# A change to a kernel

A Trainium2 kernel in raw Bass. Each change is traced through the code before it is run; then its result is given, and at the end why.

## The inputs

From the reference program:

~~~python
kernel_name = 'mk_decoder_postln_d1_seqx_r8_faa8b7'
~~~

The reference program's inputs, by name, type and shape:

~~~text
x: float32 [8, 256, 128]
ctx_1024: float32 [8, 256, 128]
L0_attn_ln_w: float32 [128]
L0_attn_ln_b: float32 [128]
L0_attn_W_in: float32 [128, 580]
L0_attn_dt_bias: float32 [4]
L0_attn_A_log: float32 [4]
L0_attn_D: float32 [4]
L0_attn_rms_w: float32 [256]
L0_attn_W_out: float32 [256, 128]
L0_xattn_Wq: float32 [128, 128]
L0_xattn_bq: float32 [128]
L0_xattn_Wk: float32 [128, 128]
L0_xattn_bk: float32 [128]
L0_xattn_Wv: float32 [128, 128]
L0_xattn_bv: float32 [128]
L0_xattn_Wo: float32 [128, 128]
L0_xattn_bo: float32 [128]
L0_ffn_gate_kernel: float32 [128, 8]
L0_ffn_w0: float32 [8, 128, 512]
L0_ffn_w1: float32 [8, 128, 512]
L0_ffn_wo: float32 [8, 512, 128]
~~~

## The kernel

This version passes the check below. Parts that the changes do not touch are left out, as marked.

~~~python
from contextlib import ExitStack
import itertools
import numpy as np
import concourse.bass as bass
from concourse import mybir
F32 = mybir.dt.float32
F32R = mybir.dt.float32r
I32 = mybir.dt.int32
U32 = mybir.dt.uint32
BF16 = mybir.dt.bfloat16
ACT = mybir.ActivationFunctionType
ALU = mybir.AluOpType
AX_X = mybir.AxisListType.X
P = 128
B = 8
S = 256
D = 128
NT = B * S // P
TPS = S // P
# ... lines 20 to 26 left out
AH = 16
# ... lines 28 to 32 left out
PAIRS_B = AH // 2
NPAIR = PAIRS_B * B
# ... lines 35 to 43 left out
PAIRS = T * TOPK
FULL_BATCHES = (5, 7)
FULL_TILES = [-(-(b * S * TOPK - NE * (P - 1)) // P) for b in FULL_BATCHES]
LAST_PART = len(FULL_BATCHES)
PART_BATCHES = (*FULL_BATCHES, B)
TILE_GROUPS = [slice(t, u) for t, u in zip([0, *FULL_TILES], [*FULL_TILES, SLOT_TILES])]
ROW, ROW_CODE, ROW_WEIGHT = D + 2, D, D + 1
EXPERT_ROWS = T + P
SLOT_ROWS = P + NE * EXPERT_ROWS
W_HEAD, W_REST, W_OUT, W_ALL = 0, 2 * FF, 4 * FF, 6 * FF
W_RING = NT * D // FF
PIECES = 3 * NE
XG, AHEAD = 8, 4
LAST_ADDED = SLOT_TILES - 3
XT, TURNED_AHEAD, DOWN_LAG, HS = 3, 2, 3, 3
SCALE = 1.0 / float(np.sqrt(np.float32(HD)))
LEADS_IN = 33
FIRST_TILES, FIRST_PACE, PACE = 7, 3, 4
GROUP = 4
TURNED_SUMS = 2
END_TILES, END_BY_ACT = (0, 2, 6, 10, 14, 16), 12
END_LAST = len(END_TILES) - 2
LAGS = (('load_queries', 12), ('query', 11), ('turn_x1', 10), ('mix_norm', 9), ('mix_residual', 7), ('mix_project', 7), ('turn_mixed', 6))
TILE_LAGS = (('mix_square', 5), ('mix', 3), ('mix_matrix', 0), ('mix_exps', -1), ('scale_inputs', -5), ('mask_decays', -3), ('load_sums', -10))
# ... lines 68 to 75 stand in the diff
    return [slice(e - w, e) for e, w in zip(ends, widths)], ends[-1]
(IDENT, W_IN, LN_W, LN_B, DT_BIAS), N_FIRST = columns(P, DIN, 1, 1, NH)
(W_K, W_V, B_Q, B_K, B_V), N_KV = columns(D, D, 1, 1, D)
(ROPE_CS, W_O_MIX, A_LOG), N_MIX = columns(2 * TPS * 2 * ROPE, 2 * D, NH)
(CAUSAL, BELOW, ABOVE, EXPERT_OFFSET, W_Q, W_O, B_O, D_SKIP, RMS_W, GATE, MASK, CODES, SPARE, IOTA, ROW_BASE, FULL_BASE), N_REST = columns(
    P, P, P, 1, D, D, D, NH, 2, NE, NE, B * TOPK * TPS, SLOT_TILES, SLOT_TILES, 1, 1)
Y_RING = 6
class Queue:
    def __init__(self, engine):
        self.engine, self.reached = engine, {}
    def wait_ge(self, sem, value):
        if self.reached.get(id(sem), 0) < value:
            self.engine.wait_ge(sem, value)
            self.reached[id(sem)] = value
class Own:
    def __init__(self, queue, sem):
        self.queue, self.sem, self.n = queue, sem, 0
    def step(self, instruction):
        instruction.then_inc(self.sem, 1)
        self.n += 1
    def settle(self):
        self.queue.wait_ge(self.sem, self.n)
class Bank:
    def __init__(self, queue):
        self.queue, self.sem, self.value = queue, None, 0
    def freed_at(self, sem, value):
        self.sem, self.value = sem, value
# ... lines 103 to 108 stand in the diff
    for stage, lag in LAGS:
        for b in range(B):
            if n == tile_step(TPS * b + TPS - 1) + lag:
                yield stage, b
                if stage == "query":
                    yield "load_keys", b
    for stage, lag in TILE_LAGS:
        for t in range(NT):
            if n == tile_step(t) + lag:
                yield stage, t
def after_attention(n):
    for (stage, lag), sooner in zip(AFTER, SOONER):
        for b in range(B):
            if n == PAIRS_B * (b + 1) + 1 + (sooner if b >= SOON_FROM else lag):
                yield from stage(b)
def whole(name):
    return lambda b: ((name, b),)
def half(name, part):
    return lambda b: ((name, b, part),)
READY = ("rank_chosen", "gate_top", "turn_heads", "out_project", "divide")
AFTER = (
    (lambda b: (("rank_chosen", b), ("place_chosen", b)), 15),
    (whole("gate_top"), 9),
    (whole("choose"), 10),
# ... lines 133 to 143 left out
COUNTED = PAIRS_B * FULL_BATCHES[0] + 1 + 15
END_HALVES = {
    0: (("silu_table",), ("weigh", NPAIR // 2 - 1, 0), ("split_x2", B - 2)),
    1: (("weigh", NPAIR // 2 - 1, 1), ("evacuate", B - 1, 1)),
# ... lines 148 to 205 left out
def tiles_step(n):
# ... lines 207 to 209 left out
    if n == NPAIR - 4:
        for i in range(AHEAD):
            yield "load_tile", i
    if n == NPAIR - 2:
# ... lines 214 to 216 left out
def middle_order():
    piece = 0
    for n in range(FIRST_STEP, NPAIR):
        quad, odd = divmod(n, 2)
        exps = n if 0 <= n < NPAIR else None
        maxima = n + LEAD if 0 <= n + LEAD < NPAIR else None
        if exps is not None or maxima is not None:
            yield "scores", exps, maxima
        if exps is not None:
            yield "exps", exps
        if maxima is not None:
            yield "maxima", maxima
        for stage, lag in (("split_maxima", SPLIT_LAG), ("maxima_out", ROWS_LAG)):
            b, late = divmod(n + LEAD + 1 - lag, PAIRS_B)
            if not late and 1 <= b <= B:
                yield stage, b - 1
        yield from (stage for stage in after_attention(n) if stage[0] in READY)
        weighed = quad - 1
        if 0 <= weighed < NPAIR // 2:
            yield "weigh", weighed, odd
            if odd and weighed % GR == GR // 2 - 1:
                yield "evacuate", weighed // GR, 0
        yield from (stage for stage in after_attention(n) if stage[0] not in READY)
        yield from mixer_step(n)
        if n == LAST_MIXER + 4:
            for i in range(W_RING):
                yield "load_weights", i
        elif n >= LAST_MIXER + 6 and piece < PIECES:
            yield "split_weights", piece
            if W_RING <= piece + 2 < PIECES:
                yield "load_weights", piece + 2
            piece += 1
        yield from tiles_step(n)
        if UNREAD_FROM <= n < 4 and n != 2 or n >= ALL_MAXIMA - 1:
# ... lines 251 to 258 stand in the diff
            yield "clear_rows", h - CLEAR_FROM
        yield from half_tile
HALF_SET, ZO_SET, E_SET, ZEROS_SET, VALS_ONES, ROUTE_CONSTS, W_OUT_SET = 1, 3, 4, 5, 6, 10, 12
ONE_SET, SP_IN, DT_READY, A_READY, AV_ZERO = 1, 2, 3, 4, 5
SP_EXP, SP_LN, NEG_A_EXP, CS_SET, DEC_SET = 1, 2, 3, 4, 7
SUMS_MM, CS_T = 1, 2
USED, SELECTED, ADDRESSED = 6, 7, 8
RANKED, ADDRESSES = 5, 6
SIGNALS = (
    "consts_g steps_pe steps_v steps_a own_v "
    "var own_g rstd xn xn_t hT proj_mm proj dts rot ctx_t cT kv_mm split_hi split_lo valsb "
    "bc_t bcT score_mm score diff fall xdt skip xdec decay mat state_mm state off_mm "
    "y_mm y_sum y_gated sq yT_t yT rms_in rms out_mm r1 ln1_var ln1_in ln1 x1 x1_t x1T "
    "q_mm max_mm nmax nm_split nm_t nm_out exp_mm probs av_mm av_lo av_hi heads_t o_norm o_t oT wo_mm "
    "r2 ln2_var ln2_in ln2 x2 x2_t x2T rows_x2 gate_mm logit ge topped chosen rank_mm counted w_hi w_lo "
    "xg_t xT_hi xT_lo up_mm sil hid turn_mm hsT_hi hsT_lo down_mm y_half y_add y_x2 y_last "
    "end_var end_in end_scaled end_ln out_act out_dve"
).split()
ARRIVALS = (
    "rows0 rows1 rows2 rows3 ctx_g0 ctx_g1 w_first w_kv w_rest init_dram cs_out cs0 cs1 cs2 cs3 kw0 kw1 kr0 kr1 kr2 kr3 qw0 qw1 "
    "qr0 qr1 qr2 qr3 mr0 mr1 mr2 mr3 e0 e1 e2 e3 slots0 slots1 g0 g1 g2 g3 g4 g5 g6 g7 "
    "y_out0 y_out1 y_out2 y_out3 y_out4 y_out5 out_done"
).split()
def build(nc, A, out):
    ctx = ExitStack()
    with ctx:
        def sb(name, shape, dt=F32):
            return ctx.enter_context(nc.sbuf_tensor(name, shape, dt))
        psum = ctx.enter_context(nc.psum_tensor("banks", [P, 8, BANK], F32))
        def bank(n, k=1):
# ... lines 289 to 291 left out
        TE, V, C, G = nc.tensor, nc.vector, nc.scalar, nc.gpsimd
        EXPS, MAXIMA, AV, MISC, Y_SUMS, MIX = bank(0, 2), bank(2, 2), bank(4), bank(5), bank(6), bank(7)
        first, kv, rest = sb("first", [P, N_FIRST]), sb("kv", [P, N_KV]), sb("rest", [P, N_REST])
        ident, w_in, dt_bias = first[:, IDENT], first[:, W_IN], first[:, DT_BIAS]
        wk, wv, bv = kv[:, W_K], kv[:, W_V], kv[:, B_V]
        causal, after, before = rest[:, CAUSAL], rest[:, BELOW], rest[:, ABOVE]
# ... lines 298 to 437 left out
        def maxima_of(n):
            return bank(6, 2) if second_slot(n) else MAXIMA
# ... lines 440 to 451 left out
        def tile_ready(i):
            return 3 * sum(i >= n for n in FULL_TILES) + ADDRESSED
# ... lines 454 to 461 left out
        def sync_program():
# ... lines 463 to 468 left out
            SY.dma_start(mix_params[:, :], A["mix"]).then_inc(a["w_rest"], 16)
# ... lines 470 to 485 left out
                SY.dma_start(k_dram[b, :, 1, :], rest).then_inc(a[f"kw{slot}"], 16)
            def query(b):
                slot = b % 2
                head, rest = (split_qk[:, slot, i, :].bitcast(F32) for i in range(2))
                q.wait_ge(s["split_hi"], B + b + 1)
                q.wait_ge(s["split_lo"], B + b + 1)
                SY.dma_start(q_dram[b, :, 0:2, :], head.unsqueeze(1).to_broadcast([P, 2, S])).then_inc(a[f"qw{slot}"], 16)
                SY.dma_start(q_dram[b, :, 2, :], rest).then_inc(a[f"qw{slot}"], 16)
            def load_keys(b):
                r = b % RING
                q.wait_ge(a[f"kw{b % 2}"], 32 * (b // 2 + 1))
                q.wait_ge(a["init_dram"], INIT)
                q.wait_ge(s["exp_mm"], PAIRS_B * (b - RING + 1))
                for j in range(GJ):
                    src = k_dram[b, 32 * j:32 * j + 32].rearrange("(r d) c q -> (d c) r q", r=GR)
                    SY.dma_start(keys[32 * j:32 * j + 32, r, :, :].bitcast(F32), src).then_inc(a[f"kr{r}"], 16)
            def load_queries(b):
                r = b % RING
                q.wait_ge(a[f"qw{b % 2}"], 32 * (b // 2 + 1))
                q.wait_ge(a["init_dram"], INIT)
                q.wait_ge(s["exp_mm"], PAIRS_B * (b - RING + 1))
                for j in range(GJ):
                    src = q_dram[b, 32 * j:32 * j + 32].rearrange("(r d) c q -> (d c) r q", r=GR)
                    SY.dma_start(queries[32 * j:32 * j + 32, r, :, :].bitcast(F32), src).then_inc(a[f"qr{r}"], 16)
# ... lines 510 to 516 stand in the diff
                SY.dma_start(cs_dram, cs_rows[:, :]).then_inc(a["cs_out"], 16)
            def load_sums(t):
                if t < TURNED_SUMS:
                    return
                q.wait_ge(a["cs_out"], 16)
                q.wait_ge(s["decay"], t - 3)
                src = cs_dram[NH * t:NH * (t + 1)].rearrange("(o h) l -> o (h l)", o=1).to_broadcast([P, NH * P])
                SY.dma_start(cs_wide[:, t % 4].rearrange("p h l -> p (h l)"), src).then_inc(a[f"cs{t % 4}"], 16)
            def clear_rows(e):
                q.wait_ge(s["steps_v"], 3 * LAST_PART + USED)
                at = SY.value_load(clear_at[0:1, e:e + 1], min_val=0, max_val=SLOT_ROWS - P)
                SY.dma_start(slots_dram[bass.ds(at, P), :], zeros[:, :]).then_inc(a["init_dram"], 16)
            def load_tile(i):
                q.wait_ge(s["steps_v"], tile_ready(i))
                for r in range(2):
                    batches = range(r, PART_BATCHES[sum(i >= n for n in FULL_TILES)], 2)
                    q.wait_ge(a[f"slots{r}"], 16 * len(batches) * TOPK * TPS)
                q.wait_ge(a["init_dram"], INIT + 16 * NE * (i >= FULL_TILES[-1]))
                q.wait_ge(s["exp_mm"], PAIRS_B * (FULL_BATCHES[0] + 1))
                q.wait_ge(s["y_x2"], i - XG + 1)
                at = SY.value_load(tile_at[0:1, 1, i:i + 1], min_val=0, max_val=SLOT_ROWS - P)
                SY.dma_start(xg[:, i % XG, :], slots_dram[bass.ds(at, P), :]).then_inc(a[f"g{i % XG}"], 16)
            def load_weights(n):
                e, i = divmod(n, 3)
# ... lines 541 to 551 left out
            stages = dict(keys_values=keys_values, query=query, load_keys=load_keys, load_queries=load_queries,
# ... lines 553 to 566 left out
        def tensor_program():
            q = Queue(nc.tensor)
            misc, mix_bank = Bank(q), Bank(q)
            misc.freed_at(s["fall"], TURNED_SUMS)
            def turn_normed(t):
# ... lines 572 to 575 left out
                TE.transpose(bank(slot)[:, 0:P], xn[:, t, :], ident).then_inc(s["xn_t"], 1)
# ... lines 577 to 584 left out
            def turn_context(b):
                q.wait_ge(a[f"ctx_g{b // 4}"], 16)
                q.wait_ge(s["valsb"], TPS * b)
                for k in range(TPS):
                    m = TE.transpose(bank(6)[:, k * P:(k + 1) * P], ctx_in[:, TPS * b + k, :], ident)
# ... lines 590 to 600 left out
            def turn_bc(g):
# ... lines 602 to 604 left out
                for i in range(2):
                    m = TE.transpose(bank(g)[:, i * P:(i + 1) * P],
                                     rot[:, i, GROUP * g:GROUP * (g + 1), :].rearrange("p t n -> p (t n)"), ident)
                m.then_inc(s["bc_t"], 1)
            def unread(k, n=S):
                q.wait_ge(s["proj"], NT)
                q.wait_ge(s["dts"], NT)
                for _ in range(k):
                    TE.matmul(bank(5)[:, 0:n], ident, w_in[:, 0:n], start=True, stop=True)
            def sums():
                q.wait_ge(s["steps_v"], A_READY)
                q.wait_ge(s["valsb"], NT)
                q.wait_ge(s["split_lo"], B)
                a_flat = a_raw[:, :, :].rearrange("p t h -> p (t h)")
                TE.matmul(bank(6)[0:NT * NH, 0:P], a_flat, causal, start=True, stop=True)
                TE.matmul(bank(7)[:, 0:NT * NH], after, a_flat, start=True, stop=True).then_inc(s["steps_pe"], 1)
                unread(1, P)
                q.wait_ge(s["steps_a"], CS_SET)
                TE.transpose(bank(6)[:, P:P + NT * NH], cs_rows[:, :], ident[0:NT * NH, 0:NT * NH]).then_inc(s["steps_pe"], 1)
                unread(1, P)
                q.wait_ge(s["steps_a"], CS_SET + 2)
                for t in range(TURNED_SUMS):
                    for h in range(NH):
                        m = TE.transpose(sums_turned(t)[:, h * P:(h + 1) * P], cs[:, t, h:h + 1].to_broadcast([P, P]), ident)
                    m.then_inc(s["steps_pe"], 1)
            def unread_step(n):
                if n < 0:
                    q.wait_ge(s["score"], GROUP)
                    for _ in range(1 + (n >= -9)):
# ... lines 634 to 652 stand in the diff
                    at, g = in_group(t)
                    m = TE.matmul(bank(t % GROUP)[:, g * P:(g + 1) * P], bcT[at, g, 0, :], bcT[at, g, 1, :],
                                  start=True, stop=True, tile_position=(at.start, 0))
                m.then_inc(s["score_mm"], 1)
            def mix_matrix(t):
                b, k = divmod(t, TPS)
                if k == 0:
                    at, _ = in_group(t + 1)
                    q.wait_ge(s["steps_a"], DEC_SET)
                    q.wait_ge(s["xdec"], b + 1)
                    mix_bank.wait()
                    TE.matmul(MIX[at, 0:DI], rot[:, 0, t, :], xdec[:, b % 2].rearrange("p h c -> p (h c)"),
                              start=True, stop=True, tile_position=(0, at.start)).then_inc(s["state_mm"], 1)
                    mix_bank.freed_at(s["state"], b + 1)
            def mix(t):
                b, k = divmod(t, TPS)
                r, ring = t % 3, t % 4
                q.wait_ge(s["y_sum"], t)
                q.wait_ge(s["steps_a"], DEC_SET)
                if k == 1:
                    at, g = in_group(t)
                    q.wait_ge(s["state"], b + 1)
                    TE.matmul(Y_SUMS[:, DI:2 * DI], bcT[at, g, 1, :], state[at, :], start=True, stop=True,
                              tile_position=(at.start, 0)).then_inc(s["off_mm"], 1)
# ... lines 677 to 683 left out
            def turn_mixed(b):
# ... lines 685 to 687 left out
                mix_bank.wait()
                for k in range(TPS):
                    for c in range(2):
                        m = TE.transpose(MIX[:, (2 * k + c) * P:(2 * k + c + 1) * P], y[:, bb, k, c * P:(c + 1) * P], ident)
                m.then_inc(s["yT_t"], 1)
                mix_bank.freed_at(s["yT"], b + 1)
            def mix_project(b):
                q.wait_ge(s["yT"], b + 1)
                q.wait_ge(s["consts_g"], W_OUT_SET)
                mix_bank.wait()
                for k in range(TPS):
                    for c in range(2):
                        m = TE.matmul(MIX[:, k * D:(k + 1) * D], yT[:, k, c, :], w_out[:, c, :], start=c == 0, stop=c == 1)
                m.then_inc(s["out_mm"], 1)
                mix_bank.freed_at(s["r1"], TPS * (b + 1))
            def turn_x1(b):
                q.wait_ge(s["x1"], TPS * b + 2)
                mix_bank.wait()
                for k in range(TPS):
                    m = TE.transpose(MIX[:, k * P:(k + 1) * P], x1[:, TPS * b + k, :], ident)
                m.then_inc(s["x1_t"], 1)
                mix_bank.freed_at(s["x1T"], b + 1)
            def query(b):
                mix_bank.wait()
                q.wait_ge(s["x1T"], b + 1)
                TE.matmul(MIX[:, S:2 * S], wq[:, :], x1T[:, :], start=True, stop=True).then_inc(s["q_mm"], 1)
                mix_bank.freed_at(s["split_lo"], B + b + 1)
            def maximum(n, k, i):
                b, pr = divmod(n, PAIRS_B)
                ring, (r, half) = b % RING, divmod(pr, 2)
                j = 2 * half + i
                rows_j = slice(32 * j, 32 * j + 32)
                return TE.matmul(maxima_of(n)[:, i * BANK + k * S:i * BANK + (k + 1) * S],
                                 queries[rows_j, ring, r, k * P:(k + 1) * P], keys[rows_j, ring, r, :],
                                 start=True, stop=True, tile_position=(32 * j, 0))
            def exponent(n, k, i):
                b, pr = divmod(n, PAIRS_B)
                ring, (r, half) = b % RING, divmod(pr, 2)
                j = 2 * half + i
                rows_j = slice(32 * j, 32 * j + 32)
                return TE.matmul(EXPS[:, i * BANK + k * S:i * BANK + (k + 1) * S],
                                 keys[rows_j, ring, r, k * P:(k + 1) * P], queries[rows_j, ring, r, :],
                                 start=True, stop=True, tile_position=(32 * j, 0))
            def scores(n, later):
                if later is not None:
                    b = later // PAIRS_B
# ... lines 734 to 740 stand in the diff
                    q.wait_ge(s["score"], GROUP)
                if n is not None:
# ... lines 743 to 748 stand in the diff
                        if n is not None:
# ... lines 750 to 759 stand in the diff
                for k in range(TPS):
                    m = TE.transpose(MISC[0:2 * AH, k * P:(k + 1) * P],
                                     nm_parts[:, k].rearrange("p j i r -> p (j i r)").bitcast(F32), ident)
                m.then_inc(s["nm_t"], 1)
                misc.freed_at(s["nm_out"], b + 1)
            def weigh(quad, k):
                b, r = divmod(quad, GR)
                if k == 0:
                    q.wait_ge(s["probs"], 2 * quad + 2)
                    q.wait_ge(s["steps_v"], AV_ZERO)
                    q.wait_ge(s["av_lo"], (quad // 2 + 1) // 2)
                    q.wait_ge(s["av_hi"], quad // 2 // 2)
                for j in range(GJ):
                    m = TE.matmul(AV[32 * j:32 * j + HD + 1, r % 2 * S:(r % 2 + 1) * S],
                                  vals[:, TPS * b + k, GR * j + r, :], probs(2 * quad + j // 2)[:, j % 2, k, :],
                                  start=k == 0, stop=k == 1, tile_position=(0, 32 * j))
                if k == 1:
                    m.then_inc(s["av_mm"], 1)
            def divide(b, half):
                q.wait_ge(s["av_lo"], b + 1)
                q.wait_ge(s["av_hi"], b + 1)
                misc.wait()
                for g in range(4):
                    m = TE.transpose(MISC[:, g * P:(g + 1) * P], avT[:, g * S + half * P:g * S + (half + 1) * P], ident)
                m.then_inc(s["heads_t"], 1)
                misc.freed_at(s["o_norm"], TPS * b + half + 1)
            def turn_heads(b):
                q.wait_ge(s["o_norm"], TPS * b + 2)
                misc.wait()
                for k in range(TPS):
                    m = TE.transpose(MISC[:, k * P:(k + 1) * P], o_sb[:, k, :], ident)
                m.then_inc(s["o_t"], 1)
                misc.freed_at(s["oT"], b + 1)
            def out_project(b):
                misc.wait()
# ... lines 795 to 802 left out
            def split_x2(b):
                misc.wait()
# ... lines 805 to 807 left out
                for k in range(TPS):
                    m = TE.transpose(MISC[:, k * P:(k + 1) * P], x2[:, TPS * b + k, :], ident)
                m.then_inc(s["x2_t"], 1)
                misc.freed_at(s["x2T"], b + 1)
            def gate_top(b):
                misc.wait()
                q.wait_ge(s["x2T"], b + 1)
                for k in range(TPS):
                    for rows in COLUMN_HALVES:
                        m = TE.matmul(MISC[rows, k * NE:(k + 1) * NE], x2T[:, k * P + rows.start:k * P + rows.stop], gate[:, :],
                                      start=True, stop=True, tile_position=(0, rows.start))
                m.then_inc(s["gate_mm"], 1)
                misc.freed_at(s["logit"], b + 1)
            def rank_chosen(b):
                q.wait_ge(s["chosen"], b + 1)
                q.wait_ge(s["consts_g"], ROUTE_CONSTS)
                misc.wait()
                for t in range(TPS):
                    for u in range(t):
                        TE.matmul(MISC[:, t * NE:(t + 1) * NE], ones_b[:, :], chosen[:, u, :], start=u == 0, stop=False)
                    TE.matmul(MISC[:, t * NE:(t + 1) * NE], before_b[:, :], chosen[:, t, :], start=t == 0, stop=True)
                for t in range(TPS):
                    m = TE.matmul(MISC[:, TPS * NE:(TPS + 1) * NE], ones_b[:, :], chosen[:, t, :],
                                  start=t == 0, stop=t == TPS - 1)
                m.then_inc(s["rank_mm"], 1)
                misc.freed_at(s["counted"], b + 1)
            def rank_tiles(part):
# ... lines 835 to 841 stand in the diff
                if part:
                    misc.freed_at(s["steps_v"], 3 * part + SELECTED)
            def place_tiles(part):
                at, tiles_of = tile_sums(part)[1], TILE_GROUPS[part]
                q.wait_ge(s["steps_v"], 3 * part + SELECTED)
                if part:
                    misc.wait()
                    misc.freed_at(s["steps_v"], 3 * part + ADDRESSED)
                TE.matmul(at[:, 0, :], rest[:, EXPERT_OFFSET], to_slots[:, tiles_of], start=True, stop=True)
# ... lines 851 to 857 stand in the diff
            expert_at = {}
            def expert_of(i):
                q.wait_ge(s["steps_v"], tile_ready(i))
                expert_at[i] = TE.value_load(tile_at[0:1, 0, i:i + 1], min_val=0, max_val=(NE - 1) * W_ALL)
            def up(i):
                q.wait_ge(s["xT_hi"], i + 1)
                q.wait_ge(s["xT_lo"], i + 1)
                q.wait_ge(s["hid"], i - 1)
                q.wait_ge(s["w_lo"], PIECES)
                if i == 1:
                    q.wait_ge(s["probs"], NPAIR)
                for n, (xh, c) in enumerate(((0, W_HEAD), (0, W_REST), (1, W_HEAD))):
                    for j in range(2):
                        m = TE.matmul(up_bank(i, j), xT[:, i % XT, xh, :],
                                      all_weights[:, c + j * FF:][:, bass.ds(expert_at[i], FF)], start=n == 0, stop=n == 2)
                    if n == 1 and i + 1 < SLOT_TILES:
                        expert_of(i + 1)
                m.then_inc(s["up_mm"], 1)
            def turn_hidden(i):
                slot = i % 2
                q.wait_ge(s["hid"], i + 1)
                q.wait_ge(s["av_lo"], B)
                q.wait_ge(s["av_hi"], B)
                q.wait_ge(s["hsT_lo"], i if i < TURNED_ALONE else i - 1)
                if i == TURNED_ALONE:
                    misc.wait()
                for c in range(FC):
                    m = TE.transpose(hidden_bank(i)[:, c * P:(c + 1) * P], hid[:, slot, c * P:(c + 1) * P], ident)
                m.then_inc(s["turn_mm"], 1)
            def down(i):
                slot = i % HS
                yb, _ = shared(i)
                q.wait_ge(s["hsT_hi"], i + 1)
                q.wait_ge(s["hsT_lo"], i + 1)
                q.wait_ge(s["xT_lo"], min(i + 2 * TURNED_AHEAD + 1, SLOT_TILES))
                q.wait_ge(s["y_add"], i - 1)
                for c in range(FC):
                    w = all_weights[:, W_OUT + 2 * c * D:][:, bass.ds(expert_at[i], 2 * D)]
                    TE.matmul(yb[:, 0:2 * D], hsT[:, slot, 0, c * P:(c + 1) * P], w, start=c == 0, stop=False)
                    m = TE.matmul(yb[:, 0:D], hsT[:, slot, 1, c * P:(c + 1) * P],
                                  all_weights[:, W_OUT + 2 * c * D:][:, bass.ds(expert_at[i], D)],
                                  start=False, stop=c == FC - 1)
                m.then_inc(s["down_mm"], 1)
            front = dict(turn_normed=turn_normed, project=project, turn_context=turn_context, keys_values=keys_values,
                         turn_bc=turn_bc, sums=sums, score_tiles=score_tiles, unread=unread)
# ... lines 903 to 909 stand in the diff
                          turn_x2=turn_x2, expert_of=expert_of, up=up, turn_hidden=turn_hidden, down=down)
            for stage, *at in middle_order():
                if stage in middle:
                    middle[stage](*at)
        def vector_program():
            q = Queue(nc.vector)
            own = Own(q, s["own_v"])
            def norm_inputs(g):
                tt = range(4 * g, 4 * g + 4)
                q.wait_ge(a[f"rows{g}"], 16)
                for t in tt:
                    own.step(V.bn_stats(stats[:, t, :], x_in[:, t, :]))
                own.settle()
                for t in tt:
                    V.bn_aggr(mv[:, t, :], stats[:, t, :]).then_inc(s["var"], 1)
                if g:
                    return
                q.wait_ge(s["rstd"], 1)
                for t in tt:
                    V.tensor_scalar(xn[:, t, :], x_in[:, t, :], mv[:, t, 0:1], rstd[:, t:t + 1],
                                    ALU.subtract, ALU.mult).then_inc(s["xn"], 1)
            def project(t):
                q.wait_ge(s["proj"], t + 1)
                q.wait_ge(a["w_first"], W_FIRST)
                pb = bank(2 + 2 * (t % 2), 2)
                V.tensor_tensor(dts[:, t, :], pb[:, DZ:DIN], dt_bias[:, :], ALU.add).then_inc(s["dts"], 1)
            def keys_values(b):
                slot = b % 2
                q.wait_ge(s["split_hi"], b + 1)
                V.scalar_tensor_tensor(split_qk[:, slot, 1, :], bank(7)[:, 0:S], kv[:, B_K],
# ... lines 940 to 986 left out
            def mix_matrix(t):
# ... lines 988 to 996 left out
            def mix(t):
# ... lines 998 to 1016 left out
            def mix_residual(b):
                bb = b % 2
                q.wait_ge(s["rms"], b + 1)
                q.wait_ge(s["out_mm"], b + 1)
                q.wait_ge(s["x1"], TPS * (b - 1))
                for k in range(TPS):
                    V.scalar_tensor_tensor(r1[:, bb, k, :], MIX[:, k * D:(k + 1) * D], rms[:, bb, k:k + 1],
                                           x_in[:, TPS * b + k, :], ALU.mult, ALU.add).then_inc(s["r1"], 1)
                q.wait_ge(s["r1"], TPS * (b + 1))
                for k in range(TPS):
                    own.step(V.bn_stats(st1[:, k, :], r1[:, bb, k, :]))
                own.settle()
                for k in range(TPS):
                    V.bn_aggr(mv1[:, bb, k, :], st1[:, k, :]).then_inc(s["ln1_var"], 1)
            def mix_norm(b):
                bb = b % 2
                q.wait_ge(s["ln1"], b + 1)
                for k in range(TPS):
                    V.tensor_scalar(x1[:, TPS * b + k, :], r1[:, bb, k, :], mv1[:, bb, k, 0:1], rs1[:, bb, k:k + 1],
                                    ALU.subtract, ALU.mult).then_inc(s["x1"], 1)
            def query(b):
                slot = b % 2
                q.wait_ge(s["split_hi"], B + b + 1)
                V.scalar_tensor_tensor(split_qk[:, slot, 1, :], MIX[:, S:2 * S], kv[:, B_Q],
                                       split_qk[:, slot, 0, :].bitcast(F32), ALU.add, ALU.subtract).then_inc(s["split_lo"], 1)
            def maxima(n):
# ... lines 1043 to 1052 stand in the diff
                q.wait_ge(s["o_norm"], TPS * b + half)
                own.step(V.reciprocal(rec[:, :].rearrange("p (r j) -> p r j", r=GR), av[:, :, :, HD]))
                own.settle()
                q.wait_ge(s["o_t"], b)
                V.tensor_tensor(o_sb[:, half, :].rearrange("p (j r d) -> p r j d", r=GR, d=HD), av[:, :, :, 0:HD],
                                rec[:, :].rearrange("p (r j) -> p r j", r=GR).unsqueeze(3).to_broadcast([P, GR, GJ, HD]),
                                ALU.mult).then_inc(s["o_norm"], 1)
            def out_project(b):
                q.wait_ge(s["wo_mm"], b + 1)
                q.wait_ge(s["x1"], TPS * (b + 1))
                q.wait_ge(s["x2"], TPS * b)
                V.tensor_tensor(r2, MISC[:, 0:S].rearrange("p (k d) -> p k d", k=TPS), x1[:, TPS * b:TPS * b + TPS, :],
                                ALU.add).then_inc(s["r2"], 1)
                q.wait_ge(s["r2"], b + 1)
                for k in range(TPS):
                    own.step(V.bn_stats(st2[:, k, :], r2[:, k, :]))
                own.settle()
                for k in range(TPS):
                    V.bn_aggr(mv2[:, k, :], st2[:, k, :]).then_inc(s["ln2_var"], 1)
            def x2_norm(b):
                q.wait_ge(s["ln2"], b + 1)
                q.wait_ge(s["r1"], TPS * (b + 1))
                for k in range(TPS):
                    V.tensor_scalar(x2[:, TPS * b + k, :], r2[:, k, :], mv2[:, k, 0:1], rs2[:, k:k + 1],
# ... lines 1077 to 1097 left out
            def rank_chosen(b):
# ... lines 1099 to 1117 left out
                q.wait_ge(a[f"slots{b % 2}"], 16 * TOPK * TPS * (b // 2))
                own.step(V.tensor_reduce(places, picked[:, :, :, :].rearrange("p k t e -> p (k t) e"), AX_X, ALU.add))
# ... lines 1120 to 1127 left out
            def count_tiles(part):
# ... lines 1129 to 1137 left out
                own.step(V.tensor_reduce(rows_of[:, :], of_row[:, :], AX_X, ALU.add))
# ... lines 1139 to 1143 left out
            def rank_tiles(part):
# ... lines 1145 to 1152 left out
                if part < LAST_PART:
                    q.wait_ge(s["steps_v"], 3 * part + SELECTED)
                    own.step(V.tensor_reduce(in_full[:, :], to_slots[:, 0:tiles_of.stop], AX_X, ALU.add))
# ... lines 1156 to 1187 left out
            front = dict(project=project, keys_values=keys_values, rotate=rotate, norm_inputs=norm_inputs, softplus=softplus,
# ... lines 1189 to 1192 left out
            middle = dict(mix_matrix=mix_matrix, mix=mix, mix_residual=mix_residual, mix_norm=mix_norm,
# ... lines 1194 to 1198 left out
            for stage, *at in middle_order():
                if stage in middle:
                    middle[stage](*at)
# ... lines 1202 to 1221 left out
        def scalar_program():
            q = Queue(nc.scalar)
            C.dma_start(first[:, :], A["first"]).then_inc(a["w_first"], 16)
            C.dma_start(kv[:, :], A["kv"]).then_inc(a["w_kv"], 16)
# ... lines 1226 to 1240 left out
            def keys_values(b):
# ... lines 1242 to 1245 left out
                C.activation(split_qk[:, slot, 0, :], bank(7)[:, 0:S], ACT.Identity, bias=kv[:, B_K]).then_inc(s["split_hi"], 1)
# ... lines 1247 to 1281 left out
            def mix_matrix(t):
                b, k = divmod(t, TPS)
                if k == 0:
# ... lines 1285 to 1287 left out
                    C.activation(state[at, :], MIX[at, 0:DI], ACT.Identity).then_inc(s["state"], 1)
# ... lines 1289 to 1294 left out
            def turn_mixed(b):
                q.wait_ge(s["yT_t"], b + 1)
                q.wait_ge(s["out_mm"], b)
                C.activation(yT[:, :, :, :].rearrange("p k c l -> p (k c l)"), MIX, ACT.Identity).then_inc(s["yT"], 1)
            def turn_x1(b):
                q.wait_ge(s["x1_t"], b + 1)
                q.wait_ge(s["q_mm"], b)
                C.activation(x1T[:, :], MIX[:, 0:S], ACT.Identity).then_inc(s["x1T"], 1)
            def query(b):
# ... lines 1304 to 1308 left out
                C.activation(split_qk[:, slot, 0, :], MIX[:, S:2 * S], ACT.Identity, bias=kv[:, B_Q]).then_inc(s["split_hi"], 1)
# ... lines 1310 to 1328 left out
            def split_x2(b):
# ... lines 1330 to 1333 left out
                q.wait_ge(a[f"slots{b % 2}"], 16 * TOPK * TPS * (b // 2))
# ... lines 1335 to 1367 left out
            front = dict(turn_normed=turn_normed, project=project, turn_context=turn_context, keys_values=keys_values,
# ... lines 1369 to 1372 left out
            middle = dict(mix_exps=mix_exps, mix_matrix=mix_matrix, mix_square=mix_square, turn_mixed=turn_mixed, turn_x1=turn_x1, query=query, maxima_out=maxima_out, exps=exps, evacuate=evacuate,
                          turn_heads=turn_heads, split_x2=split_x2, split_weights=split_weights, silu_table=silu_table,
                          turn_x2=turn_x2, up=up, turn_hidden=turn_hidden, down=down)
            for stage, *at in middle_order():
                if stage in middle:
                    middle[stage](*at)
# ... lines 1379 to 1388 left out
        def pool_program():
# ... lines 1390 to 1411 left out
            def mix_matrix(t):
# ... lines 1413 to 1433 left out
                                    dec[:, t, :].unsqueeze(2).to_broadcast([P, NH, HP]), ALU.mult).then_inc(s["xdec"], 1)
            def mix(t):
                b, k = divmod(t, TPS)
                q.wait_ge(s["y_sum"], t + 1)
                G.tensor_tensor(y[:, b % 2, k, :], y[:, b % 2, k, :], proj[:, t, 0:DI], ALU.mult).then_inc(s["y_gated"], 1)
            def turn_mixed(b):
                bb = b % 2
                q.wait_ge(s["sq"], TPS * (b + 1))
                G.tensor_scalar(ss[:, bb, :], ss[:, bb, :], 1.0, DI * 1e-6, ALU.mult, ALU.add).then_inc(s["rms_in"], 1)
                q.wait_ge(s["rms_in"], b + 1)
                q.wait_ge(s["r1"], TPS * (b - 1))
                G.tensor_tensor(rms[:, bb, :], ss[:, bb, :], minus_half[:, 0:TPS], ALU.pow).then_inc(s["rms"], 1)
            def mix_residual(b):
                bb = b % 2
                q.wait_ge(s["ln1_var"], TPS * (b + 1))
                G.tensor_scalar(mv1[:, bb, :, 1], mv1[:, bb, :, 1], 1.0, 0.25 * 1e-5, ALU.mult, ALU.add).then_inc(s["ln1_in"], 1)
                q.wait_ge(s["ln1_in"], b + 1)
                q.wait_ge(s["x1"], TPS * (b - 1))
                G.tensor_tensor(rs1[:, bb, :], mv1[:, bb, :, 1], minus_half[:, 0:TPS], ALU.pow).then_inc(s["ln1"], 1)
            def out_project(b):
                q.wait_ge(s["ln2_var"], TPS * (b + 1))
                G.tensor_scalar(mv2[:, :, 1], mv2[:, :, 1], 1.0, 1e-5, ALU.mult, ALU.add).then_inc(s["ln2_in"], 1)
                q.wait_ge(s["ln2_in"], b + 1)
                q.wait_ge(s["x2"], TPS * b)
# ... lines 1458 to 1464 stand in the diff
                G.tensor_tensor(nm_parts[:, :, :, 1, :], raw, nm_parts[:, :, :, 0, :].bitcast(F32), ALU.subtract).then_inc(s["nm_split"], 1)
            def choose(b):
                q.wait_ge(s["topped"], TPS * (b + 1))
                q.wait_ge(s["counted"], b)
                q.wait_ge(s["consts_g"], E_SET)
                G.tensor_tensor(gap[:, :], top[:, :, 1], top[:, :, 0], ALU.subtract).then_inc(s["ge"], 1)
                q.wait_ge(s["ge"], 2 * b + 1)
                G.tensor_tensor(gap_e[:, :], base_e[:, :], gap[:, :], ALU.pow).then_inc(s["ge"], 1)
                if b >= CHOSEN_BY_POOL:
                    return
                q.wait_ge(a["w_rest"], W_REST_N)
                for i in range(TOPK * TPS):
                    k, t = divmod(i, TPS)
                    own.step(G.tensor_scalar(choice[:, k, t], iota[:, 0:NE], topi[:, t, k:k + 1], None, ALU.is_equal))
                own.settle()
                G.tensor_tensor(chosen[:, :, :], choice[:, 0], choice[:, 1], ALU.add).then_inc(s["chosen"], 1)
            def place_chosen(b):
                q.wait_ge(s["counted"], b + 1)
                q.wait_ge(s["rows_x2"], b + 1)
                for i in range(TOPK * TPS):
                    G.indirect_dma_start(slots_dram[:, :], bass.IndirectOffsetOnAxis(ap=place_u[:, b % 2, i:i + 1], axis=0),
                                         rows[:, b % 2, i // TPS, i % TPS, :], None).then_inc(a[f"slots{b % 2}"], 16)
            def split_weights(n):
# ... lines 1488 to 1523 left out
            middle = dict(mask_decays=mask_decays, mix_matrix=mix_matrix, scale_inputs=scale_inputs, mix=mix, turn_mixed=turn_mixed,
                          mix_residual=mix_residual, out_project=out_project, split_maxima=split_maxima, choose=choose, place_chosen=place_chosen,
                          split_weights=split_weights, down=down)
            for stage, *at in middle_order():
                if stage in middle:
                    middle[stage](*at)
# ... lines 1530 to 1562 left out
def packed(width, parts):
    out = np.zeros((P, width), np.float32)
# ... lines 1565 to 1568 left out
def arrays_of(inputs):
# ... lines 1570 to 1574 left out
    arrays["kv"] = packed(N_KV, [(W_K, w["L0_xattn_Wk"].T), (W_V, w["L0_xattn_Wv"].T), (B_Q, w["L0_xattn_bq"][:, None]),
                                 (B_K, w["L0_xattn_bk"][:, None]), (B_V, w["L0_xattn_bv"])])
    arrays["mix"] = packed(N_MIX, [(ROPE_CS, rope), (A_LOG, w["L0_attn_A_log"]),
# ... lines 1578 to 1592 left out
~~~

## The check

Each version is built for the chip and then run in the instruction-level simulator with its race detector on. The run must end, and the outputs must be finite and agree with the reference within bounds. A version can fail by a data race, a semaphore race, a deadlock, NaN or inf, wrong values, a read of memory that it has not written, or a refusal by the build. The simulator fills memory that was never written with NaN and refuses most reads of bytes that still belong to an earlier tile.

## Change 1, to the kernel above

~~~diff
--- before.py
+++ after.py
@@ -68,8 +68,8 @@
 ALL_MAXIMA = NPAIR - LEAD
 FIRST_STEP, UNREAD_FROM = -LEADS_IN - 10, -LEADS_IN
 SPLIT_LAG, ROWS_LAG = 0, 3
-UNREAD_IN_MIX = {1: S, 4: S, 5: P, 8: S, 9: P, 13: S, 16: S, 17: P, 24: S}
 MATRIX_BY_POOL = 8
+HALVED = frozenset((13, 14, 15, 16, 17, 18, 19, 20, 21, 22, 23, 24, 27, 28, 35, 36, 38, 39))
 COLUMN_HALVES = (slice(0, P // 2), slice(P // 2, P))
 def columns(*widths):
     ends = list(itertools.accumulate(widths))
@@ -103,6 +103,8 @@
     def wait(self):
         if self.sem is not None:
             self.queue.wait_ge(self.sem, self.value)
+def reductions(n):
+    return n + sum(m < n for m in HALVED)
 def tile_step(t):
     return FIRST_PACE * min(t, FIRST_TILES) + PACE * max(t - FIRST_TILES, 0) - LEADS_IN
 def mixer_step(n):
@@ -251,8 +253,6 @@
             yield "unread_step", n
         elif n % PAIRS_B == GR - 1:
             yield "unread_step", n
-        if n in UNREAD_IN_MIX:
-            yield "unread_in_mix", UNREAD_IN_MIX[n]
     for h, half_tile in enumerate(expert_halves()):
         yield from END_HALVES.get(h, ())
         if 0 <= h - CLEAR_FROM < NE:
@@ -510,7 +510,7 @@
             def maxima_out(b):
                 r = b % RING
                 q.wait_ge(s["nm_out"], b + 1)
-                q.wait_ge(s["nmax"], PAIRS_B * (b + 1))
+                q.wait_ge(s["nmax"], reductions(PAIRS_B * (b + 1)))
                 SY.dma_start(queries[3:P:16, r, :, :].bitcast(F32), nm_rows[:, :].bitcast(F32)).then_inc(a[f"mr{r}"], 16)
             def sums():
                 q.wait_ge(s["steps_a"], CS_SET)
@@ -634,19 +634,16 @@
                         TE.matmul(EXPS[:, 0:S], ident, kv[:, 0:S], start=True, stop=True)
                     return
                 if n in (ALL_MAXIMA - 1, ALL_MAXIMA):
-                    q.wait_ge(s["nmax"], NPAIR - 1)
+                    q.wait_ge(s["nmax"], reductions(NPAIR - 1))
                     TE.matmul(MIX[:, 0:S], ident, kv[:, 0:S], start=True, stop=True)
                     return
                 if n > ALL_MAXIMA:
-                    q.wait_ge(s["nmax"], NPAIR)
+                    q.wait_ge(s["nmax"], reductions(NPAIR))
                     TE.matmul(MAXIMA[:, BANK:BANK + S], ident, kv[:, 0:S], start=True, stop=True)
                     return
                 q.wait_ge(s["steps_v"], AV_ZERO)
                 for _ in range(1 + (n > 4 and n % PAIRS_B < GR)):
                     TE.matmul(AV[:, S:2 * S], ident, kv[:, 0:S], start=True, stop=True)
-            def unread_in_mix(width):
-                mix_bank.wait()
-                TE.matmul(MIX[:, 0:width], ident, kv[:, 0:width], start=True, stop=True)
             def score_tiles():
                 q.wait_ge(s["bcT"], NT // GROUP)
                 for t in range(NT):
@@ -734,7 +731,8 @@
                     q.wait_ge(a[f"qr{b % RING}"], 64 * (b // RING + 1))
                     q.wait_ge(a[f"kr{b % RING}"], 64 * (b // RING + 1))
                     slots = 2 if later - LEAD > LAST_MIXER else 1
-                    q.wait_ge(s["nmax"], later - slots + 1)
+                    freed = later - slots
+                    q.wait_ge(s["nmax"], reductions(freed) + 1 if freed in HALVED else reductions(freed + 1))
                     if second_slot(later):
                         q.wait_ge(s["y_sum"], NT)
                         mix_bank.wait()
@@ -743,6 +741,7 @@
                     b = n // PAIRS_B
                     q.wait_ge(a[f"mr{b % RING}"], MAX_ROWS * (b // RING + 1))
                     q.wait_ge(s["probs"], n)
+                apart = later is not None and freed in HALVED
                 for k in range(TPS):
                     for i in range(2):
                         last = k == TPS - 1 and i == 1
@@ -750,10 +749,15 @@
                             m = exponent(n, k, i)
                             if last:
                                 m.then_inc(s["exp_mm"], 1)
-                        if later is not None:
+                        if later is not None and not (apart and i):
                             m = maximum(later, k, i)
-                            if last:
+                            if last or later in HALVED and k == TPS - 1:
                                 m.then_inc(s["max_mm"], 1)
+                if apart:
+                    q.wait_ge(s["nmax"], reductions(later))
+                    for k in range(TPS):
+                        m = maximum(later, k, 1)
+                    m.then_inc(s["max_mm"], 1)
             def maxima_out(b):
                 q.wait_ge(s["nm_split"], 2 * (b + 1))
                 misc.wait()
@@ -835,7 +839,7 @@
                 q.wait_ge(s["steps_v"], 3 * part + USED)
                 q.wait_ge(s["consts_g"], ROUTE_CONSTS)
                 if part == 0:
-                    q.wait_ge(s["nmax"], NPAIR)
+                    q.wait_ge(s["nmax"], reductions(NPAIR))
                 else:
                     misc.wait()
                 TE.matmul(tile_sums(part)[0], before_b[:, :], used_b[:, :], start=True, stop=True).then_inc(s["steps_pe"], 1)
@@ -851,7 +855,7 @@
                 TE.matmul(at[:, 1, :], rest[:, ROW_BASE], to_slots[:, tiles_of], start=True, stop=True).then_inc(s["steps_pe"], 1)
             def turn_x2(i):
                 q.wait_ge(a[f"g{i % XG}"], 16 * (i // XG + 1))
-                q.wait_ge(s["nmax"], NPAIR)
+                q.wait_ge(s["nmax"], reductions(NPAIR))
                 q.wait_ge(s["xT_lo"], i - 1)
                 q.wait_ge(s["y_add"], i - 2 * TURNED_AHEAD - 1)
                 TE.transpose(shared(i)[1], xg[:, i % XG, 0:D], ident).then_inc(s["xg_t"], 1)
@@ -903,7 +907,7 @@
             for stage, *at in front_order():
                 if stage in front:
                     front[stage](*at)
-            middle = dict(unread_step=unread_step, unread_in_mix=unread_in_mix, mix_matrix=mix_matrix, mix=mix, turn_mixed=turn_mixed, mix_project=mix_project,
+            middle = dict(unread_step=unread_step, mix_matrix=mix_matrix, mix=mix, turn_mixed=turn_mixed, mix_project=mix_project,
                           turn_x1=turn_x1, query=query, scores=scores, maxima_out=maxima_out, weigh=weigh,
                           divide=divide, turn_heads=turn_heads, out_project=out_project, split_x2=split_x2,
                           gate_top=gate_top, rank_chosen=rank_chosen, rank_tiles=rank_tiles, place_tiles=place_tiles,
@@ -1043,10 +1047,15 @@
                 b, pr = divmod(n, PAIRS_B)
                 r, half = divmod(pr, 2)
                 most = nm[:, b % 2].rearrange("p k (j r) -> p j k r", r=GR)[:, 2 * half:2 * half + 2, :, r]
-                q.wait_ge(s["max_mm"], n + 1)
                 q.wait_ge(s["nm_split"], 2 * (b - 1))
-                V.tensor_reduce(most, maxima_of(n).rearrange("p (j k q) -> p j k q", j=2, k=TPS), AX_X, ALU.max,
-                                negate=True).then_inc(s["nmax"], 1)
+                columns = maxima_of(n).rearrange("p (j k q) -> p j k q", j=2, k=TPS)
+                if n in HALVED:
+                    for i in range(2):
+                        q.wait_ge(s["max_mm"], reductions(n) + i + 1)
+                        V.tensor_reduce(most[:, i], columns[:, i], AX_X, ALU.max, negate=True).then_inc(s["nmax"], 1)
+                else:
+                    q.wait_ge(s["max_mm"], reductions(n + 1))
+                    V.tensor_reduce(most, columns, AX_X, ALU.max, negate=True).then_inc(s["nmax"], 1)
             def divide(b, half):
                 av = MISC.rearrange("p (r j c) -> p r j c", r=GR, c=32)
                 q.wait_ge(s["heads_t"], TPS * b + half + 1)
@@ -1458,7 +1467,7 @@
                 G.tensor_tensor(rs2[:, :], mv2[:, :, 1], minus_half[:, 0:TPS], ALU.pow).then_inc(s["ln2"], 1)
             def split_maxima(b):
                 raw = nm[:, b % 2].rearrange("p k (j r) -> p k j r", r=GR)
-                q.wait_ge(s["nmax"], PAIRS_B * (b + 1))
+                q.wait_ge(s["nmax"], reductions(PAIRS_B * (b + 1)))
                 q.wait_ge(s["nm_t"], b)
                 G.tensor_copy(nm_parts[:, :, :, 0, :], raw).then_inc(s["nm_split"], 1)
                 q.wait_ge(s["nm_split"], 2 * b + 1)
~~~

### Trace

1. Hunks in order.
 - The constants lose `UNREAD_IN_MIX` and gain `HALVED`, 18 pair numbers from 13 to 39.
 - `reductions(n)` is new: n plus the count of halved pairs below n.
 - `middle_order` no longer yields `unread_in_mix`.
 - The sync `maxima_out` changes its `nmax` target.
 - `unread_step` changes two `nmax` targets, and the function `unread_in_mix` (bank 7) goes away.
 - `scores` changes its `nmax` wait, its matmul order into banks 2 and 3 (or 6 and 7), and its `max_mm` increments.
 - `rank_tiles` and `turn_x2` change `nmax` targets, and the tensor dictionary loses one entry.
 - The vector `maxima` reduces a halved pair in two instructions, with two `nmax` increments.
 - The Pool `split_maxima` changes its `nmax` target.

2. Constants: `PAIRS_B = 8` and `NPAIR = 64`. `reductions(13)=13`, `reductions(14)=15`, `reductions(25)=37`, `reductions(40)=58`, `reductions(64)=82`. The numbers 13 to 24 are 12, then 27, 28, 35, 36, 38 and 39 make 18.

3. Does PE raise `max_mm` as often as the vector engine expects?
 - Pair 0, not halved and not apart: only `last` (k=1, i=1) increments, giving 1 = `reductions(1)`.
 - Pair 13, halved, with freed 12 not halved: `later in HALVED and k == TPS - 1` fires at k=1, i=0, and `last` fires at i=1. The count goes 13 → 14 → 15. The vector waits are `reductions(13)+1 = 14` and 15.
 - Pair 14, halved and apart: k=1, i=0 increments to 16; i=1 is skipped in the loop, and the trailing block increments to 17. The vector waits for 16 and 17.
 - Pair 25, not halved but apart (24 is halved): at k=1, i=0 neither condition holds, so no increment there. The trailing `m.then_inc` gives one, 37 → 38 = `reductions(26)`.
 - Pair 40, apart and not halved: one increment, 58 → 59 = `reductions(41)`.
 - Pair 63: 81 → 82. The counts agree throughout.

4. Does the first half's increment cover all of bank 2? In the plain loop for pair 13 the order is (k0,i0), (k0,i1), (k1,i0), (k1,i1). The writes to bank 2 are (k0,i0) and (k1,i0), and the increment sits on the latter. The Trainium skill's TensorE page states that matmuls start and end in program order, so both have landed. The vector reads `columns[:, 0]`, which is columns 0 to 511, all of bank 2, while (k1,i1) may still write bank 3. These are distinct banks, which the PSUM page of the Trainium skill allows. No conflict there.

5. Can PE overwrite a half that is still being read? Take later=14, slots=1, freed=13. PE waits `nmax >= reductions(13)+1 = 14`. The vector's first `nmax` increment for 13 takes the count from 13 to 14, after its read of bank 2. The loop then runs `maximum(14, k, 0)` only, into bank 2, while the vector reads bank 3. Before the bank 3 writes PE waits `reductions(14) = 15`, which is the second half's increment. For later=13, freed=12 is not halved, so the target is `reductions(13)=13`, the full reduction. Every reuse is ordered.

6. What if slots is 2 while freed is halved? Then the trailing wait `reductions(later)` asks for pair later-1 as well, and its banks differ from those being written. That wait is stricter than needed, never weaker: freed's second half is counted below it. Pair later-1 was issued one step earlier and its vector reduction follows from that, so the wait can end. `LAST_MIXER` and `LEAD` are in left-out lines. `scores` for n=0 waits `mr0`, which comes behind the tensor `maxima_out` at step 10-LEAD, later in its step than `scores`; so LEAD is at least 11 for the starting kernel to run. Either case is safe.

7. Is there a new cycle on PE? Previously the wait for all of later-1 stood before any exponent; now it stands after the exponents of step n. The work it awaits, maxima of later-1, was fully issued in the previous `scores`, its trailing block included. On the vector queue that reduction stands in the previous step, ahead of anything depending on the current step's scores. `exp_mm` sits on the last exponent and comes no later than before. No cycle forms.

8. Names: `freed` exists only when `later is not None`, and `apart` short-circuits on that test; the other use is guarded the same way. `m` in the trailing block is assigned in its own loop. In the main loop `m.then_inc` for exponent and maximum each follow their own assignment, so neither signal lands on the wrong instruction.

9. Two row tiles in one bank? For fixed i, pairs alternate `half`, so j goes 0 → 2 on bank 2. Matmuls from different row tiles there are separated by the `nmax` wait of step 5. Within a pair, i=0 and i=1 go to different banks. The exponent with the same j goes to banks 0 and 1. Nothing collides.

10. Vector operands: `most` is [P, 2, 2], `most[:, i]` is [P, 2], and `columns[:, i]` is [P, 2, 256] in PSUM. The reduction over X gives [P, 2], written to SBUF with one PSUM input. The two halves write disjoint `nm` elements, and `nm_split >= 2*(b-1)` is still waited before both. Swapping the two waits changes nothing.

11. Readers of `nm`: `split_maxima` waits `reductions(8(b+1))`; for b=1 that is `reductions(16)=19`, the 16 pairs plus 13, 14 and 15. The sync `maxima_out` uses the same number before it writes row 3 of `queries`, so every maximum that reads those rows has ended. `Queue.reached` is monotone, and these targets rise. In these lines `nmax`, `max_mm` and `nm_split` are each incremented only by compute instructions of one engine, so different increments cannot meet a wait on them.

12. Removed block: `unread_in_mix` took `mix_bank.wait()`, wrote bank 7 and never called `freed_at`. Did a later stage lean on that wait? Of the printed bank 7 users, `mix_matrix`, `turn_mixed`, `mix_project`, `turn_x1`, `query` and second-slot `scores` each call `mix_bank.wait()` themselves, and the cache skips only waits actually made. Its result was never read, and its `start=True` bits matter to nobody, since each printed group starts with its own `start=True`. The yield and dictionary entry go with it.

13. The other targets: `reductions(63)=81` and `reductions(64)=82` in `unread_step`, `rank_tiles` and `turn_x2` mean all 63 or 64 pairs, as 63 and 64 did. A further old-style `nmax` or `max_mm` wait in left-out lines cannot be checked; none is printed.

14. Weighing: no fault found. The riskiest access is `maximum(later, k, 1)` into bank 3 while the vector may still be reading the freed second half; `q.wait_ge(s["nmax"], reductions(later))` closes it. The forecast is that the run ends with matching values.

Verdict before the run: it passes the check (chance of passing: 91 in 100).

### Result

The version passed the check.

## Why change 1 passed

A near version failed with a data race:

~~~text
PsumBankConflict: PSUM bank conflict (core 0): DVE READ(banks) and the earlier PE WRITE(banks) both use PSUM bank 2, partitions 0-31, and nothing orders them: the earlier instruction is PE instruction #366 and engine DVE is only synchronized with PE instructions through #364.
Prior Instruction I-1581 :  PE Matmult out=[dt.float32@banks_set+1280:[[4096, 128], [1, 256]]] in=[dt.float32r@scores_in_set+525824:[[8192, 32], [1, 256]], dt.float32r@scores_in_set+530048:[[8192, 32], [1, 128]]] start_tensor_calc=True stop_tensor_calc=True tile_size=(32, 128) tile_position=(64, 0) 
[cut]
~~~

From that version to this one:

~~~diff
--- before.py
+++ after.py
@@ -70,5 +70,5 @@
 SPLIT_LAG, ROWS_LAG = 0, 3
 MATRIX_BY_POOL = 8
-HALVED = frozenset(range(13, 45))
+HALVED = frozenset((13, 14, 15, 16, 17, 18, 19, 20, 21, 22, 23, 24, 27, 28, 35, 36, 38, 39))
 COLUMN_HALVES = (slice(0, P // 2), slice(P // 2, P))
 def columns(*widths):
@@ -742,7 +742,6 @@
                     q.wait_ge(a[f"mr{b % RING}"], MAX_ROWS * (b // RING + 1))
                     q.wait_ge(s["probs"], n)
-                for k in range(TPS):
-                    if later is not None and k:
-                        q.wait_ge(s["nmax"], reductions(freed + 1))
+                apart = later is not None and freed in HALVED
+                for k in range(TPS):
                     for i in range(2):
                         last = k == TPS - 1 and i == 1
@@ -751,8 +750,13 @@
                             if last:
                                 m.then_inc(s["exp_mm"], 1)
-                        if later is not None:
+                        if later is not None and not (apart and i):
                             m = maximum(later, k, i)
-                            if last or later in HALVED and i == 1:
+                            if last or later in HALVED and k == TPS - 1:
                                 m.then_inc(s["max_mm"], 1)
+                if apart:
+                    q.wait_ge(s["nmax"], reductions(later))
+                    for k in range(TPS):
+                        m = maximum(later, k, 1)
+                    m.then_inc(s["max_mm"], 1)
             def maxima_out(b):
                 q.wait_ge(s["nm_split"], 2 * (b + 1))
@@ -1047,7 +1051,7 @@
                 columns = maxima_of(n).rearrange("p (j k q) -> p j k q", j=2, k=TPS)
                 if n in HALVED:
-                    for k in range(TPS):
-                        q.wait_ge(s["max_mm"], reductions(n) + k + 1)
-                        V.tensor_reduce(most[:, :, k], columns[:, :, k], AX_X, ALU.max, negate=True).then_inc(s["nmax"], 1)
+                    for i in range(2):
+                        q.wait_ge(s["max_mm"], reductions(n) + i + 1)
+                        V.tensor_reduce(most[:, i], columns[:, i], AX_X, ALU.max, negate=True).then_inc(s["nmax"], 1)
                 else:
                     q.wait_ge(s["max_mm"], reductions(n + 1))
~~~

The easiest break is letting the vector engine reduce part of a bank while PE still writes the rest of that bank. `maximum` writes to `i * BANK + k * S`, so each bank holds both `k` parts of one `i`.

The near version split by `k`. Its increment fired at `i == 1`, after `k` = 0, and `columns[:, :, k]` read half of both banks. PE then wrote `k` = 1 into a bank being read. The message shows this: offset 1280 = 2·512 + 256 is bank 2, `i` = 0, `k` = 1. `tile_position=(64, 0)` makes it an odd pair, likely 13. PE #366 lies beyond #364, likely the `k` = 0 increment.

The passing version splits by `i`. `k == TPS - 1` signals after both writes to the bank, and `columns[:, i]` stays inside that bank. For reuse, the loop skips `i` = 1 when `apart`; `q.wait_ge(s["nmax"], reductions(later))` then holds the second bank until it has been read.

The deciding rule, stated by the Trainium skill's PSUM page and enforced in the message, is per bank and quadrant: disjoint columns do not separate two engines. By that page the near version's overlap would also collide on a chip (not run).

The trace in hindsight. The forecast was right. Steps 4 and 5 decided it: one increment covers a whole bank, and each bank's reuse has its own `nmax` wait.

One false statement, in step 7: "Previously the wait for all of later-1 stood before any exponent". The old target `later - slots + 1` is `later` only for `slots` = 1; for `slots` = 2 it is `later - 1`, which covers pairs through `later - 2`. The other half of that sentence, "now it stands after the exponents of step n", holds only where `apart` is true; elsewhere the whole wait still stands before the exponents. The queue-order argument still closes that step.

Step 12's list omits `unread_step`, which writes `MIX` behind an `nmax` wait. Steps 6 and 13 touch left-out lines (`LAST_MIXER`, other waits). The pass settles for the simulator the doubt about unseen old-style targets.

To carry over. When a PSUM read is split so that it starts before all its matmuls end, check that each part's increment follows the last write to every bank and quadrant that the part reads. Check the reuse wait for each bank likewise.
